# A change to a kernel

A Trainium2 kernel in raw Bass. Each change is traced through the code before it is run; then its result is given, and at the end why.

## The inputs

From the reference program:

~~~python
kernel_name = 'mk_gps_d1_gnn_r32_d39d21'
~~~

The reference program's inputs, by name, type and shape:

~~~text
x: float32 [3125, 256]
src: int32 [50000]
dst: int32 [50000]
edge_weight: float32 [50000]
L0_gnn_weight_l: float32 [256, 256]
L0_gnn_bias_l: float32 [256]
L0_gnn_weight_r: float32 [256, 256]
L0_gnn_bias_r: float32 [256]
L0_mix_wq: float32 [256, 256]
L0_mix_wk: float32 [256, 256]
L0_mix_wv: float32 [256, 256]
L0_mix_wo: float32 [256, 256]
L0_mix_bo: float32 [256]
L0_mix_ln_k_g: float32 [64]
L0_mix_ln_k_b: float32 [64]
L0_mix_ln_v_g: float32 [64]
L0_mix_ln_v_b: float32 [64]
L0_ffn_gate_w: float32 [256, 16]
L0_ffn_gate_b: float32 [16]
L0_ffn_w1: float32 [16, 256, 512]
L0_ffn_b1: float32 [16, 512]
L0_ffn_w2: float32 [16, 512, 256]
L0_ffn_b2: float32 [16, 256]
L0_ffn_gamma: float32 [256]
L0_ffn_beta: float32 [256]
~~~

## The kernel

This version passes the check below. Parts that the changes do not touch are left out, as marked.

~~~python
import itertools
from contextlib import ExitStack
import numpy as np
import concourse.bass as bass
from concourse import mybir
ALU = mybir.AluOpType
ACT = mybir.ActivationFunctionType
AX_X = mybir.AxisListType.X
F32 = mybir.dt.float32
I32 = mybir.dt.int32
U32 = mybir.dt.uint32
BF16 = mybir.dt.bfloat16
FP16 = mybir.dt.float16
P = 128
N = 3125
D = 256
DC = D // P
NT = -(-N // P)
TAIL = N - (NT - 1) * P
HEAD = 64
NE = 16
FF = 512
FC = FF // P
EPS = 1e-5
E = 50000
EP = 125
EC = E // EP
PARTS = (40, 60, 100, 100, 100)
PN = len(PARTS)
HB = 10
# ... lines 31 to 37 stand in the diff
LAST_HALF = [2 - (EP * n <= (2 * g - 1) * P) for n, g in zip(PARTS, GROUPS)]
GT, JT = sum(GROUPS), sum(PAIRS)
NGM, NPM, CWM = max(GROUPS), max(PAIRS), max(CODES)
RING, RSP = 16, 8
BIAS16 = 8192.0
assert sum(PARTS) == EC and all(n % HB == 0 for n in PARTS) and HB % 2 == 0 and CWM <= 512 and NPM <= P
TB = 5
TI = NT // TB
CAP = 3328
DUMMY = NE * CAP
TRASH = DUMMY + P
ZROWS = TRASH + 2 * P
# ... lines 50 to 52 left out
K_CAP, K_VAL, K_TR, K_COL, K_END = 896, 912, 912 + NT, 912 + 3 * NT, 914 + 3 * NT
NMAX = max(PARTS)
H_TRI, H_ONE, H_ROW, H_END = 0, P, 2 * P, 2 * P + 512
def packed_table():
    h = np.zeros((P, H_END), np.float32)
    h[:, H_TRI:H_TRI + P] = np.arange(P)[:, None] < np.arange(P)[None, :]
    h[:, H_ONE:H_ONE + P] = 1
    h[:, H_ROW:H_ROW + 512] = np.repeat(np.arange(256), 2)
    top = (h.view(np.uint32) >> 16).astype(np.uint16)
    return np.ascontiguousarray(top).view(np.float32)
def constant_table():
    p = np.arange(P)[:, None]
    q = np.arange(P)[None, :]
    same = p // HEAD == q // HEAD
    c = np.zeros((P, K_END), np.float32)
    c[:, K_ID:K_ID + P] = p == q
    c[:, K_TRI:K_TRI + P] = p < q
    c[:, K_ONE:K_ONE + P] = 1
    c[:, K_CEN:K_CEN + P] = (p == q) - same / HEAD
    c[:, K_MSK:K_MSK + P] = same
    c[:, K_IOTA:K_IOTA + 256] = np.arange(256)
    c[:, K_CAP:K_CAP + NE] = np.arange(NE) * CAP
    real = p + P * np.arange(NT)[None, :] < N
# ... lines 76 to 82 stand in the diff
    def cut(self, shape, dt=F32):
        size = 2 if dt in (BF16, FP16) else 4
        n = int(np.prod(shape))
        words = -(-n * size // 4)
        assert self.at + words <= self.words, (self.at, words, self.words)
        v = self.tensor[:, self.at:self.at + words]
        self.at += words
        if dt != F32:
            v = v.bitcast(dt)
        v = v[:, 0:n]
        if len(shape) == 2:
            v = v.rearrange("p (a b) -> p a b", a=shape[0])
        elif len(shape) == 3:
            v = v.rearrange("p (a b c) -> p a b c", a=shape[0], b=shape[1])
        return v
# ... lines 98 to 108 left out
    def link(self, ins, apart=False):
        self.n += 1
        ins.then_inc(self.sem, 1)
        self.eng.wait_ge(self.sem, self.base + self.n)
        if apart:
            self.eng.nop(nofuse=True)
# ... lines 115 to 126 left out
class Phase:
# ... lines 128 to 130 left out
    def sb(self, name, shape, dt=F32):
        return self.ctx.enter_context(self.nc.sbuf_tensor(name, [P] + shape, dt))
    def sem(self, name):
        self.used.append(self.nc.alloc_semaphore(f"{self.tag}_{name}"))
# ... lines 135 to 159 left out
def halves(k, g):
    return range(LAST_HALF[k] if g == GROUPS[k] - 1 else 2)
LANDINGS = [list(itertools.accumulate(len(halves(k, g)) for k in range(PN) for g in range(GROUPS[k]) if (G0[k] + g) % RING == r))
            for r in range(RING)]
def work_pieces(k):
    return (3 * (PARTS[k + 1] // HB) + 3 if k + 1 < PN else 0) + (SORT_STEPS if k + 2 < PN else 0)
# ... lines 166 to 168 left out
def edge_stage(nc, m):
    with ExitStack() as ctx:
        ph = Phase(nc, ctx, "edge")
        e = slice(0, EP)
        a = Arena(m.W1, NE * DC * FF)
        wq_sb, wk_sb, wv_sb, wo_sb, wr_sb, wl = (a.cut([DC, D]) for _ in range(6))
        kg_sb, kb_sb, vg_sb, vb_sb = a.cut([HEAD]), a.cut([HEAD]), a.cut([1]), a.cut([1])
        wkv, woT = a.cut([DC, 2 * D]), a.cut([DC, D])
        src_i, dst_i, ew_i, t_i, u_i = (a.cut([EC], I32) for _ in range(5))
        packed = a.cut([H_END], BF16)
        onehot = a.cut([NT * NMAX], BF16)
# ... lines 180 to 186 stand in the diff
        tri_h, ones_h = packed[:, H_TRI:H_TRI + P], packed[:, H_ONE:H_ONE + P]
        iota2 = packed[:, H_ROW:H_ROW + 512].rearrange("p (a b) -> p a b", b=2)
# ... lines 189 to 201 stand in the diff
        ends_i, over, quad = ph.sb("end_int", [NT], I32), ph.sb("is_past", [NT]), ph.sb("quad", [3])
        slot, slot_i, slot_j, slot_f = ph.sb("slot", [NMAX]), ph.sb("slot_i", [NMAX], I32), ph.sb("slot_j", [NMAX], I32), ph.sb("slot_f", [NMAX])
        bias_rows = ph.sb("bias_rows", [D])
# ... lines 205 to 211 stand in the diff
        s = {n: ph.sem(n) for n in names.split()}
        x_in, h_stored, landed = ph.sems("x_in", TI), ph.sems("h_stored", TB), ph.sems("landed", RING)
        w_total = 16 * 14
        pair_tile = [m.bank[b][:, 0:D] for b in (0, 1, 7)]
        place_bank = m.bank[2:4]
        b_kv, b_acc, b_misc = m.bank[4], m.bank[5], m.bank[6]
        b_ks, b_vs = m.bank[5][:, D:D + P], m.bank[5][:, D + P:D + P + DC]
        b_mixed, b_weff, b_mix = m.bank[2], m.bank[3], (m.bank[4], m.bank[6])
        b_t, b_h = m.bank[0:2], m.bank[4:6]
        block = ctx.enter_context(nc.Block())
        @block.sync
        def _(sp):
            for to, of in ((src_i, m.src), (dst_i, m.dst)):
                sp.dma_start(to[e, :], of.rearrange("(p t) -> p t", p=EP)).then_inc(s["edges"], 16)
            sp.wait_ge(s["cleared"], 1)
# ... lines 227 to 235 left out
            for k in range(PN):
                for g in range(GROUPS[k]):
                    G = G0[k] + g
                    sp.wait_ge(landed[G % RING], 16 * LANDINGS[G % RING][G // RING])
                    sp.sem_inc(s["arrived"], 1)
                    if BACK <= G and G - BACK + RING < GT:
                        kb = max(q for q in range(PN) if G0[q] <= G - BACK)
                        if G - BACK == G0[kb]:
                            sp.wait_ge(s["tabled"], kb + 1)
                        done = sp.value_load(rows[0:1, kb, 2, G - BACK - G0[kb]:G - BACK - G0[kb] + 1], min_val=1, max_val=JT)
                        sp.wait_ge(s["paired"], done)
                        sp.sem_inc(s["free"], 1)
                    for x in range(NE) if k == PN - 1 else ():
                        if W1_FIRST + x * (GROUPS[k] - 1 - W1_FIRST) // (NE - 1) != g:
# ... lines 250 to 255 left out
        def _(pool):
            G = nc.gpsimd
            for t in range(NT):
                if t % TB == 0:
                    pool.wait_ge(s["norm_ready"], t // TB + 1)
                wait(pool, s["xt_psum"], t - TB)
                G.tensor_scalar(xn[:, t % 6, :], m.Y[:, t, :], rstd[:, t:t + 1], shift[:, t:t + 1], ALU.mult,
                                ALU.add).then_inc(s["xn_ready"], 1)
            for k in range(TB):
                pool.wait_ge(h_stored[k], 16 * TI)
            for k in range(PN):
                pool.wait_ge(s["index_ready"], k + 1)
                pool.nop(nofuse=True)
                for g in range(GROUPS[k]):
                    g_all = G0[k] + g
                    wait(pool, s["free"], g_all - RING + 1)
                    for h in halves(k, g):
                        G.indirect_dma_start(m.fetched[:, g_all % RING, h, :], None, m.h_table,
                                             bass.IndirectOffsetOnAxis(ap=index[:, k % 2, g, h:h + 1], axis=0)).then_inc(landed[g_all % RING], 16)
        @block.scalar
        def _(act):
            A = nc.scalar
            act.dma_start(ew_i.bitcast(F32)[e, :], m.ew.rearrange("(p t) -> p t", p=EP)).then_inc(s["edges"], 16)
            act.dma_start(packed.bitcast(F32), m.consts[:, K_END:K_END + H_END // 2]).then_inc(s["packed"], 16)
            act.dma_start(m.C[:, :], m.consts[:, 0:K_END]).then_inc(s["consts"], 16)
            act.dma_start(wl[:, :, :], chunked(m.wl)).then_inc(s["wl_loaded"], 16)
            for to, of in ((wk_sb, m.wk), (wv_sb, m.wv), (wo_sb, m.wo), (wq_sb, m.wq), (wr_sb, m.wr)):
                act.dma_start(to[:, :, :], chunked(of)).then_inc(s["w_loaded"], 16)
            for to, of in ((kg_sb, m.kg), (kb_sb, m.kb)):
                act.dma_start(to[:, :], of.unsqueeze(0).to_broadcast([P, HEAD])).then_inc(s["w_loaded"], 16)
# ... lines 286 to 291 stand in the diff
                act.wait_ge(s["var_ready"], g + 1)
                A.activation(rstd[:, g * TB:(g + 1) * TB], mv[:, g * TB:(g + 1) * TB, 1], ACT.Sqrt,
                             bias=eps_x[:, :]).then_inc(s["rooted"], 1)
            def copy_t(t):
                act.wait_ge(s["xt_psum"], t + 1)
                A.copy(m.xnT[:, t, :], b_t[t % 2][:, 0:D]).then_inc(s["xt_ready"], 1)
            def copy_h(t):
                act.wait_ge(s["h_psum"], t + 1)
                wait(act, h_stored[t % TB], 16 * (t // TB))
                A.copy(hs[:, t % TB, 0, :], b_h[t % 2][:, 0:D]).then_inc(s["h_ready"], 1)
                A.activation(hs[:, t % TB, 1, :], b_h[t % 2][:, 0:D], ACT.Copy, scale=-1.0).then_inc(s["h_ready"], 1)
            take_root(0)
            for t in range(NT):
                if t % TB == 3 and t // TB + 1 < TI:
                    take_root(t // TB + 1)
                copy_t(t)
                if t:
                    copy_h(t - 1)
            copy_h(NT - 1)
            act.wait_ge(s["prepared"], 1)
# ... lines 312 to 330 stand in the diff
                A.activation(squares[:, :], b_kv[:, :], ACT.Square).then_inc(s["squared"], 1)
# ... lines 332 to 337 stand in the diff
                if J + LEAD < JT:
                    spread_weights(J + LEAD)
                if (i := tile_at(J, KV_FIRST + 1, KV_EVERY)) is not None:
                    square(i)
                if (i := tile_at(J, KV_FIRST + 3, KV_EVERY)) is not None:
                    kv_root(i)
                if J == FOLD + 4:
                    act.wait_ge(s["mixed_psum"], 1)
                    A.activation(mixed[:, :, :], b_mixed[:, :].rearrange("p (c d) -> p c d", c=DC), ACT.Copy,
                                 scale=1.0 / N).then_inc(s["mixed_ready"], 1)
        shown_at, counted_at, numbered_at = {}, {}, {}
        @block.vector
        def _(dve):
            V = nc.vector
            c = Chain(dve, s["link"])
            buckets = [dve.alloc_register(f"bucket{u}") for u in range(8)]
            col = m.C[:, K_COL:K_COL + 1]
            def stats(g):
                dve.wait_ge(x_in[g], 32 if g == TI - 1 else 16)
                for t in range(g * TB, (g + 1) * TB):
                    V.bn_stats(st6[:, t, :], m.Y[:, t, :]).then_inc(s["stats"], 1)
                for t in range(g * TB, (g + 1) * TB):
                    dve.wait_ge(s["stats"], t + 1)
                    last = V.bn_aggr(mv[:, t, :], st6[:, t, :])
                last.then_inc(s["var_ready"], 1)
            def factors(g):
                at = slice(g * TB, (g + 1) * TB)
                dve.wait_ge(s["rooted"], g + 1)
                c.link(V.reciprocal(rstd[:, at], rstd[:, at]))
                V.scalar_tensor_tensor(shift[:, at], mv[:, at, 0], -1.0, rstd[:, at], ALU.mult, ALU.mult).then_inc(s["norm_ready"], 1)
            def edges_of(k):
                return slice(COL0[k], COL0[k] + PARTS[k])
# ... lines 370 to 372 left out
            def count_part(k):
                n = PARTS[k]
                hot, run = hot_of(k)
                twos = [EP, NT, n // 2, 2]
                V.tensor_tensor(hot.rearrange("p b (q r) -> p b q r", r=2),
                                in_pairs(bucket[e, edges_of(k)]).unsqueeze(1).to_broadcast(twos),
                                iota2[e, 0:NT, :].unsqueeze(2).to_broadcast(twos), ALU.is_equal).then_inc(s["counted"], 1)
                yield
                dve.wait_ge(s["counted"], k + 1)
                for b in range(NT):
                    last = V.tensor_tensor_scan(run[:, b, :], hot[:, b, :], hot[:, b, :], 0.0, ALU.add, ALU.max)
                    if b % 5 == 4 and b < NT - 1:
                        yield
                c.link(last)
            def order_part(k):
                dve.wait_ge(s["summed"], k + 1)
                sums = [b_misc[:, at:at + NT * HB].rearrange("p (b t) -> p b t", b=NT) for at in (0, NT * HB)]
# ... lines 390 to 392 left out
                c.link(V.tensor_tensor(base[:, :], ends[:, :], total[:, :], ALU.subtract))
                c.link(V.tensor_copy(ends_i[:, :], ends[:, :]))
                c.link(V.scalar_tensor_tensor(base[:, :], base[:, :], 1.0, before[:, :], ALU.subtract, ALU.add))
            def slots_of(k):
                n = PARTS[k]
                hot, run = hot_of(k)
                by_slot = chosen_slot[e, 0:NT * n].rearrange("p (t b) -> p t b", b=NT)
                for b in range(NT):
                    last = V.scalar_tensor_tensor(by_slot[:, :, b], run[:, b, :], base[e, b:b + 1], hot[:, b, :], ALU.add, ALU.mult)
                    if b % 5 == 4 and b < NT - 1:
                        yield
                c.link(last)
                yield
                c.link(V.tensor_reduce(slot[e, 0:n], by_slot, AX_X, ALU.add))
                yield
                c.link(V.tensor_copy(slot_i[e, 0:n], slot[e, 0:n]))
# ... lines 409 to 416 stand in the diff
                last = slice(0, NT - 1)
                c.link(V.tensor_scalar(over[:, last], floor[:, last], col, None, ALU.is_le))
                c.link(V.tensor_reduce(quad[:, 2:3], over[:, last], AX_X, ALU.add))
                c.link(V.scalar_tensor_tensor(quad[:, 2:3], quad[:, 2:3], float(J0[k] + 1), col, ALU.add, ALU.add))
                c.link(V.tensor_tensor(floor[:, :], floor[:, :], m.iota[:, 0:NT], ALU.add))
                c.link(V.tensor_scalar(over[:, last], floor[:, last], col, None, ALU.is_lt))
                c.link(V.tensor_reduce(quad[:, 0:1], over[:, last], AX_X, ALU.add))
                V.scalar_tensor_tensor(quad[:, 1:2], col, float(G0[k] + 1), quad[:, 0:1], ALU.add, ALU.subtract).then_inc(s["quad_ready"], 1)
            def keep_rows(k):
# ... lines 426 to 486 stand in the diff
                if j % 8 == 0:
                    dve.wait_ge(s["tabled"], k + 1)
                    dve.load(buckets, rows[0:1, k, 0, j:j + 8])
                at = dve.snap(buckets[j % 8], min_val=0, max_val=NT - 1)
                dve.wait_ge(s["paired"], J + 1)
                wait(dve, s["added"], J)
                wait(dve, s["mix_added"], mixes)
                tile = m.Y[:, bass.ds(at, 1), :]
                V.tensor_tensor(tile, tile, pair_tile[J % 3].unsqueeze(1), ALU.add).then_inc(s["added"], 1)
            def add_mix(i, J):
                dve.wait_ge(s["mix_psum"], i + 1)
# ... lines 498 to 504 left out
            def scale_kv(i):
# ... lines 506 to 508 left out
                V.scalar_tensor_tensor(kv[:, :].rearrange("p (h d) -> p h d", d=HEAD),
                                       b_kv[:, :].rearrange("p (h d) -> p h d", d=HEAD), float(HEAD) ** 0.5,
                                       rs[:, :].unsqueeze(2).to_broadcast([P, 8, HEAD]),
                                       ALU.mult, ALU.mult).then_inc(s["kv_ready"], 1)
            def fold_kv():
                dve.wait_ge(s["kv_used"], NT)
                dve.wait_ge(s["w_loaded"], w_total)
                heads = lambda v: v.rearrange("p (h d) -> p h d", d=HEAD)
                kg2, kb2 = (v[:, :].unsqueeze(1).to_broadcast([P, 2, HEAD]) for v in (kg_sb, kb_sb))
                c.link(V.tensor_copy(vsum[:, :], b_vs))
                for h in range(DC):
                    k_sum = t2[:, h, 0:HEAD]
                    V.tensor_tensor(k_sum, b_ks[:, h * HEAD:(h + 1) * HEAD], kg_sb[:, :], ALU.mult)
                    c.link(V.tensor_tensor(heads(t1[:, h, :]), heads(b_acc[:, h * P:(h + 1) * P]), kg2, ALU.mult))
                    V.scalar_tensor_tensor(k_sum, kb_sb[:, :], float(N), k_sum, ALU.mult, ALU.add)
                    c.link(V.scalar_tensor_tensor(heads(t1[:, h, :]), kb2, vsum[:, h:h + 1], heads(t1[:, h, :]), ALU.mult, ALU.add))
                    c.link(V.tensor_scalar(k_sum, k_sum, vb_sb[:, :], None, ALU.mult))
                    c.link(V.scalar_tensor_tensor(heads(t1[:, h, :]), heads(t1[:, h, :]), vg_sb[:, :],
                                                  k_sum.unsqueeze(1).to_broadcast([P, 2, HEAD]), ALU.mult, ALU.add))
                    last = V.tensor_tensor(kvT[:, h, :], t1[:, h, :], m.mask, ALU.mult)
                last.then_inc(s["kv_folded"], 1)
            def window_work(k):
                if k + 1 < PN:
                    for q in range(PARTS[k + 1] // HB):
                        yield from show(k + 1, q)
                        shown_at[k + 1, q] = now
                        yield
                if k + 2 < PN:
                    yield from count_part(k + 2)
                    counted_at[k + 2] = now
                    yield
                if k + 1 < PN:
                    yield from read_table(k + 1)
                    yield
                if k + 2 < PN:
                    order_part(k + 2)
                    yield
                    pair_numbers(k + 2)
                    numbered_at[k + 2] = now
                    yield
                    yield from slots_of(k + 2)
                    yield
                    keep_rows(k + 2)
                    yield
            now = -1
            V.memset(m.Y[:, NT - 1, :], 0.0).then_inc(s["cleared"], 1)
            V.memset(zero_h[:, :], 0.0)
            V.memset(eps_kv[:, :], HEAD * EPS)
            c.link(V.memset(eps_x[:, :], EPS))
            dve.wait_ge(s["edges"], 48)
            c.link(V.tensor_scalar(u_i[e, :], src_i[e, :], 7, None, ALU.logical_shift_right))
            c.link(V.tensor_copy(bucket[e, :], u_i[e, :]))
            dve.wait_ge(s["packed"], 16)
            for _ in count_part(0):
                pass
            stats(0)
            order_part(0)
            factors(0)
            stats(1)
            slots = slots_of(0)
            for _ in range(5):
                next(slots)
            factors(1)
            for _ in slots:
                pass
            stats(2)
            dve.wait_ge(s["consts"], 16)
            encode(edges_of(0))
            factors(2)
            for q in range(PARTS[0] // HB):
                for _ in show(0, q):
                    pass
                if q + 3 < TI:
                    stats(q + 3)
                    factors(q + 3)
            pair_numbers(0)
            for _ in read_table(0):
                pass
            encode(slice(COL0[1], EC))
            keep_rows(0)
            for _ in count_part(1):
# ... lines 590 to 592 left out
            for _ in slots_of(1):
                pass
            keep_rows(1)
            for k in range(PN):
                work, pieces, done = window_work(k), work_pieces(k), 0
                for j in range(PAIRS[k]):
# ... lines 599 to 602 left out
                    while done < min(pieces, -(-(j + 1) * pieces // (PAIRS[k] - 4))):
# ... lines 604 to 624 left out
        def _(pe):
            T = nc.tensor
            arrive = [pe.alloc_register(f"arrive{u}") for u in range(8)]
            def sum_counts(k):
# ... lines 629 to 631 left out
                for at, w in ((0, tri_h), (NT * HB, ones_h)):
                    for q in range(n // HB):
                        last = T.matmul(b_misc[:, at:at + NT * HB].rearrange("p (b t) -> p b t", b=NT), w[e, :],
                                        hot[:, :, q * HB:(q + 1) * HB], start=(q == 0), stop=(q == n // HB - 1))
# ... lines 636 to 641 left out
            def open_places(k):
                wait(pe, s["table"], k)
                for h in range(2):
                    T.matmul(place_bank[h][:, 0:CODES[k]], zero_h[:, 0:P], zero_h[:, 0:CODES[k]], start=True, stop=False)
            def close_places(k):
                for h in range(2):
                    last = T.matmul(place_bank[h][:, 0:CODES[k]], zero_h[:, 0:P], zero_h[:, 0:CODES[k]], start=False, stop=True)
                last.then_inc(s["closed"], 1)
            def place(k, q, lo, hi):
                B = B0[k] + q
                if q == 0 and lo == 0:
                    open_places(k)
                pe.wait_ge(s["shown"], B + 1)
                cols = codes[e, B % 2, 0:HB * CODES[k]].rearrange("p (q c r) -> p q c r", q=HB // 2, r=2)
                for n in range(lo, hi):
                    for h in range(2):
                        last = T.matmul(place_bank[h][:, 0:CODES[k]], rowhot[e, B % 2, n // 2, h * P:(h + 1) * P, n % 2],
                                        cols[:, n // 2, :, n % 2], start=False, stop=False)
                if hi == HB:
                    last.then_inc(s["placed"], 1)
                    if q == PARTS[k] // HB - 1:
                        close_places(k)
            def turn(t):
                pe.wait_ge(s["xn_ready"], t + 1)
                wait(pe, s["xt_ready"], t - 1)
                for x in range(DC):
                    last = T.transpose(b_t[t % 2][:, x * P:(x + 1) * P], xn[:, t % 6, x * P:(x + 1) * P], m.ident)
                last.then_inc(s["xt_psum"], 1)
            def project(t):
                pe.wait_ge(s["xt_ready"], t + 1)
# ... lines 672 to 675 left out
                last.then_inc(s["h_psum"], 1)
            pe.wait_ge(s["packed"], 16)
            sum_counts(0)
            pe.wait_ge(s["consts"], 16)
            pe.wait_ge(s["wl_loaded"], 16)
            for t in range(NT):
# ... lines 682 to 684 left out
                if t in (19, 24):
                    place(0, (t - 19) // 5, 0, HB)
            project(NT - 1)
            place(0, 2, 0, HB)
            place(0, 3, 0, HB)
            turn_rows(0)
            sum_counts(1)
            pe.wait_ge(s["w_loaded"], w_total)
# ... lines 693 to 704 left out
            def keys(i):
                if i == 0:
                    T.matmul(b_acc[:, :], zero_h[:, 0:P], zero_h[:, :], start=True, stop=False)
# ... lines 708 to 711 left out
            def accumulate(i):
# ... lines 713 to 723 left out
                if done:
                    last = T.matmul(b_acc[:, :], zero_h[:, 0:P], zero_h[:, :], start=False, stop=True)
# ... lines 726 to 733 left out
            def add_pair(k, j):
                J = J0[k] + j
                if j == 0:
                    pe.wait_ge(s["tabled"], k + 1)
                if j % 8 == 0:
                    pe.load(arrive, rows[0:1, k, 1, j:j + 8])
                arrivals = pe.snap(arrive[j % 8], min_val=1, max_val=GT)
                at = pe.snap((arrivals + (RING - 1)) & (RING - 1), min_val=0, max_val=RING - 1)
                pe.wait_ge(s["arrived"], pe.snap(arrivals & 511, min_val=1, max_val=GT))
                pe.wait_ge(s["spread_made"], 2 * (J + 1))
                wait(pe, s["added"], J - 2)
                for h in range(2):
                    last = T.matmul(pair_tile[J % 3], spread[:, J % RSP, h, :],
                                    m.fetched[:, bass.ds(at, 1), h, :].rearrange("p a d -> p (a d)"), start=(h == 0), stop=(h == 1))
                last.then_inc(s["paired"], 1)
            for k in range(PN):
                for j in range(PAIRS[k]):
# ... lines 751 to 754 left out
                    for q in range(PARTS[k + 1] // HB) if k + 1 < PN else ():
                        if J == shown_at[k + 1, q] + 1:
                            place(k + 1, q, 0, HB // 2)
                        if J == shown_at[k + 1, q] + 2:
                            place(k + 1, q, HB // 2, HB)
# ... lines 760 to 783 left out
def route_stage(nc, m):
    with ExitStack() as ctx:
        ph = Phase(nc, ctx, "route")
        gate, gate_b = ph.sb("gate_w", [DC, NE]), ph.sb("gate_b", [NE])
        st6, mv, rstd, eps = ph.sb("rt_stats", [TB, 6]), ph.sb("rt_mean_var", [TB, 2]), ph.sb("rt_rstd", [NT]), ph.sb("rt_eps", [1])
        root = ph.sb("rt_root", [TB])
        shift_x, zs, zT = ph.sb("rt_shift", [NT]), ph.sb("z_slots", [3, D]), ph.sb("zT_slots", [2, D])
        logit, top, top_at = ph.sb("logits", [TB, NE]), ph.sb("top8", [TB, 8]), ph.sb("top8_at", [TB, 8], U32)
        top_f, chosen = ph.sb("top_f", [TB, 2]), ph.sb("chosen", [NT, 2, NE])
        both, seen = ph.sb("both_onehots", [TB, NE], BF16), ph.sb("seen", [NE], BF16)
        tri_h, ones_h = ph.sb("tri_bf16", [P], BF16), ph.sb("ones_bf16", [P], BF16)
        new, pos, pick = ph.sb("newly_seen", [NE]), ph.sb("positions", [TB, NE]), ph.sb("picked", [TB, 2, NE])
        row_i = ph.sb("scatter_row", [NT, 2], I32)
        b1_rows, zeros = ph.sb("b1_rows", [P]), ph.sb("zeros", [D])
        n_i, n_j, n_f, tiles = ph.sb("n_i", [NE], I32), ph.sb("n_j", [NE], I32), ph.sb("n_f", [NE]), ph.sb("tiles", [NE])
        tile_end, shift = ph.sb("tile_end", [NE]), ph.sb("region_shift", [NE])
        over, ex_f, row_f, valid = ph.sb("over", [MT, NE]), ph.sb("expert_f", [MT]), ph.sb("row_f", [MT]), ph.sb("valid", [MT])
        pad_i = ph.sb("pad_row", [NE], I32)
        fid, ex2 = ph.sb("fetch_f", [NT, 2]), ph.sb("exp_gap", [NT])
        picked2 = over[:, 0:2 * NT, :]
        names = ("params w2_in var_ready rooted link cleared norm_ready z_ready zT_psum zT_ready z_kept logit_psum logit_read "
# ... lines 805 to 809 left out
        def _(sp):
            sp.dma_start(gate[:, :, :], m.gate_w.rearrange("(c p) e -> p c e", p=P)).then_inc(s["params"], 16)
            sp.dma_start(gate_b[:, :], m.gate_b.unsqueeze(0).to_broadcast([P, NE])).then_inc(s["params"], 16)
            sp.dma_start(b1_rows[0:NE * FC, :], m.b1.rearrange("e (c f) -> (e c) f", f=P)).then_inc(s["params"], 16)
            sp.dma_start(m.b2_rows[0:NE, :], m.b2).then_inc(s["params"], 16)
            sp.dma_start(m.gamma_b[:, :], m.gamma.unsqueeze(0).to_broadcast([P, D])).then_inc(s["params"], 16)
            sp.dma_start(m.beta_b[:, :], m.beta.unsqueeze(0).to_broadcast([P, D])).then_inc(s["params"], 16)
            for e in range(NE):
                sp.dma_start(m.w2_sb[:, e, :, :], m.w2[e].rearrange("(c p) d -> p c d", p=P)).then_inc(s["w2_in"], 16)
            sp.wait_ge(s["cleared"], 1)
            sp.dma_start(m.routed[DUMMY:DUMMY + P, :], zeros[:, :]).then_inc(s["pads"], 16)
            sp.wait_ge(s["pads_ready"], 1)
            for e in range(NE):
                row = sp.value_load(pad_i[0:1, e:e + 1], min_val=0, max_val=DUMMY - P)
                sp.dma_start(m.routed[bass.ds(row, P), :], zeros[:, :]).then_inc(s["pads"], 16)
# ... lines 825 to 828 left out
        def _(pool):
            for t in range(NT):
# ... lines 831 to 833 left out
                for r in range(2):
                    nc.gpsimd.indirect_dma_start(m.routed, bass.IndirectOffsetOnAxis(ap=row_i[:, t, r:r + 1], axis=0),
# ... lines 836 to 838 left out
        def _(act):
            A = nc.scalar
            def take_root(i):
                act.wait_ge(s["var_ready"], i + 2)
                A.activation(root[:, :], mv[:, :, 1], ACT.Sqrt, bias=eps[:, :]).then_inc(s["rooted"], 1)
            def normalise(i, k):
# ... lines 845 to 847 left out
                A.activation(zs[:, k % 3:k % 3 + 1, :], m.Y[:, bass.ds(t, 1), :], ACT.Identity, bias=shift_x[:, bass.ds(t, 1)],
                             scale=rstd[:, bass.ds(t, 1)]).then_inc(s["z_ready"], 1)
                act.wait_ge(s["z_ready"], t + 1)
                A.copy(m.Z[:, bass.ds(t, 1), :], zs[:, k % 3:k % 3 + 1, :]).then_inc(s["z_kept"], 1)
            def copy_t(i, k):
# ... lines 853 to 855 left out
                A.copy(zT[:, k % 2, :], b_t[k % 2][:, 0:D]).then_inc(s["zT_ready"], 1)
            def body(i):
                act.wait_ge(s["norm_ready"], i + 1)
# ... lines 859 to 871 left out
            A.copy(m.b1_cols[:, :], b_b[:, 0:NE * FC]).then_inc(s["z_kept"], 1)
            act.wait_ge(s["gap_ready"], 1)
            A.activation(ex2[:, :], m.share[:, :, 1], ACT.Exp).then_inc(s["gap_exp"], 1)
        @block.tensor
        def _(pe):
# ... lines 877 to 895 left out
            def rank(i):
# ... lines 897 to 899 left out
                for k in range(TB - 1):
                    T.matmul(b_r[:, (k + 1) * NE:TB * NE], ones_h[:, :], both[:, k:k + 1, :].to_broadcast([P, TB - 1 - k, NE]),
# ... lines 902 to 917 left out
        def _(dve):
            V = nc.vector
            c = Chain(dve, s["link"])
            V.memset(zeros[:, :], 0.0).then_inc(s["cleared"], 1)
            V.memset(eps[:, :], EPS).then_inc(s["var_ready"], 1)
# ... lines 923 to 925 left out
            def variances(i):
# ... lines 927 to 931 left out
                last.then_inc(s["var_ready"], 1)
            def factors(i):
                dve.wait_ge(s["rooted"], i + 1)
                c.link(V.reciprocal(root[:, :], root[:, :]))
                V.tensor_copy(rstd[:, bass.ds(i * TB, TB)], root[:, :])
                V.scalar_tensor_tensor(shift_x[:, bass.ds(i * TB, TB)], mv[:, :, 0], -1.0, root[:, :], ALU.mult,
                                       ALU.mult).then_inc(s["norm_ready"], 1)
# ... lines 939 to 943 left out
            def choose(i):
                at = bass.ds(i * TB, TB)
                dve.wait_ge(s["logit_psum"], i * TB + TB)
                V.tensor_tensor(logit[:, :, :], b_l[:, 0:TB * NE].rearrange("p (t e) -> p t e", e=NE),
                                gate_b[:, :].unsqueeze(1).to_broadcast([P, TB, NE]), ALU.add).then_inc(s["logit_read"], 1)
# ... lines 949 to 1024 left out
            V.tensor_tensor(m.share[:, :, 1], m.share[:, :, 1], m.share[:, :, 0], ALU.subtract).then_inc(s["gap_ready"], 1)
# ... lines 1026 to 1032 left out
def expert_stage(nc, m):
    UN = 4
    with ExitStack() as ctx:
        ph = Phase(nc, ctx, "expert")
# ... lines 1037 to 1059 left out
        def _(sp):
            def load(i, k):
                j = i * UN + k
                row = sp.value_load(m.tile_row_i[0:1, bass.ds(j, 1)], min_val=0, max_val=DUMMY)
                wait(sp, s["zT_psum"], j - 1)
                sp.dma_start(z[:, k % 2, :], m.routed[bass.ds(row, P), :]).then_inc(loaded[k % 2], 16)
            step(load)(sp)
        @block.scalar
        def _(act):
            def stage_w1(i, k):
# ... lines 1070 to 1072 left out
                nc.scalar.copy(w1_now[:, k % 2:k % 2 + 1, :, :].rearrange("p a c f -> p a (c f)"),
                               m.w1_sb[:, bass.ds(expert, 1), :, :].rearrange("p a c f -> p a (c f)")).then_inc(s["w1_staged"], 1)
# ... lines 1075 to 1085 left out
            def store(i, k):
                j = i * UN + k
                act.wait_ge(s["y_ready"], j + 1)
                act.dma_start(m.expert_out[bass.ds(j * P, P), :], y[:, k % 2, :]).then_inc(stored[k % 2], 16)
# ... lines 1090 to 1102 left out
        def _(pool):
# ... lines 1104 to 1107 left out
        def _(pe):
# ... lines 1109 to 1148 left out
        def _(dve):
# ... lines 1150 to 1166 left out
def combine_stage(nc, m):
    with ExitStack() as ctx:
        ph = Phase(nc, ctx, "combine")
# ... lines 1170 to 1173 left out
        s = {n: ph.sem(n) for n in "link eps_ready var_ready rooted centred result tail_out mix_staged mixT_psum mixT_ready diagonal_ready sum_psum".split()}
# ... lines 1175 to 1178 left out
        def _(sp):
            def store(i, k):
                t = i * TB + k
                sp.wait_ge(s["result"], t + 1)
                sp.dma_start(m.out[bass.ds(t * P, P), :], o[:, k, :]).then_inc(stored[k], 16)
# ... lines 1184 to 1196 left out
        def _(pool):
            for t in range(NT):
                k = t % TB
                wait(pool, s["sum_psum"], t - TB + 1)
                for r in range(2):
                    nc.gpsimd.indirect_dma_start(got[:, k, r, :], None, m.expert_out,
                                                 bass.IndirectOffsetOnAxis(ap=m.fetch_i[:, t, r:r + 1], axis=0)).then_inc(landed[k], 16)
        @block.scalar
        def _(act):
            A = nc.scalar
            def stage_mix(i, k):
                t = i * TB + k
                wait(act, s["mixT_psum"], t - last_use(k, 2, TB) + 1)
                A.copy(mix_now[:, k % 2:k % 2 + 1, :], m.mix[:, bass.ds(t, 1), :]).then_inc(s["mix_staged"], 1)
            def copy_mix(i, k):
# ... lines 1212 to 1214 left out
                A.copy(mixT[0:NE, k % 2, :], b_mT[k % 2][0:NE, 0:P]).then_inc(s["mixT_ready"], 1)
                for r in range(2):
                    last = A.activation(diagonal[:, k % 2, r * P:(r + 1) * P], m.ident, ACT.Copy,
                                        scale=m.share[:, bass.ds(t, 1), r:r + 1].rearrange("p a b -> p (a b)"))
                last.then_inc(s["diagonal_ready"], 1)
            def take_root(i, k):
                act.wait_ge(s["var_ready"], i * TB + k + 1)
                A.activation(root[:, k, :], mv[:, k, 1:2], ACT.Sqrt, bias=eps[:, :]).then_inc(s["rooted"], 1)
# ... lines 1223 to 1235 left out
        def _(pe):
# ... lines 1237 to 1261 left out
        def _(dve):
# ... lines 1263 to 1265 left out
            def stats(i, k):
                dve.wait_ge(s["sum_psum"], i * TB + k + 1)
                c.link(V.bn_stats(st6[:, k, :], b_sum[k][:, 0:D]), apart=True)
                V.bn_aggr(mv[:, k, :], st6[:, k, :]).then_inc(s["var_ready"], 1)
            def finish(i, k):
                t = i * TB + k
                dve.wait_ge(s["rooted"], t + 1)
                c.link(V.reciprocal(root[:, k, :], root[:, k, :]))
                V.scalar_tensor_tensor(y[:, k, :], b_sum[k][:, 0:D], mv[:, k, 0:1], m.gamma_b[:, :], ALU.subtract,
                                       ALU.mult).then_inc(s["centred"], 1)
                dve.wait_ge(s["centred"], t + 1)
                wait(dve, stored[k], i * 16)
                V.scalar_tensor_tensor(o[:, k:k + 1, :], y[:, k:k + 1, :], root[:, k, :], m.Y[:, bass.ds(t, 1), :],
                                       ALU.mult, ALU.add).then_inc(s["result"], 1)
# ... lines 1280 to 1292 left out
    m.x, m.src, m.dst, m.ew, m.consts, m.out = x, src, dst, ew, consts, out
# ... lines 1294 to 1301 left out
        ph = Phase(nc, ctx, "whole")
# ... lines 1303 to 1305 left out
        m.center, m.mask, m.iota = m.C[:, K_CEN:K_CEN + P], m.C[:, K_MSK:K_MSK + P], m.C[:, K_IOTA:K_IOTA + 256]
        m.Y = ph.sb("nodes", [NT, D])
        m.W1 = ph.sb("w1_all", [NE * DC * FF])
# ... lines 1309 to 1343 left out
~~~

## The check

Each version is built for the chip and then run in the instruction-level simulator with its race detector on. The run must end, and the outputs must be finite and agree with the reference within bounds. A version can fail by a data race, a semaphore race, a deadlock, NaN or inf, wrong values, a read of memory that it has not written, or a refusal by the build. The simulator fills memory that was never written with NaN and refuses most reads of bytes that still belong to an earlier tile.

## Change 1, to the kernel above

~~~diff
--- before.py
+++ after.py
@@ -31,7 +31,7 @@
 COL0 = [sum(PARTS[:k]) for k in range(PN)]
 GROUPS = [-(-EP * n // (2 * P)) for n in PARTS]
 PAIRS = [g + NT - 1 for g in GROUPS]
-CODES = [g + 3 * j for g, j in zip(GROUPS, PAIRS)]
+CODES = [4 * g for g in GROUPS]
 G0 = [sum(GROUPS[:k]) for k in range(PN)]
 J0 = [sum(PAIRS[:k]) for k in range(PN)]
 B0 = [c // HB for c in COL0]
@@ -76,7 +76,8 @@
     c[:, K_VAL:K_VAL + NT] = real
     c[:, K_TR:K_TR + 2 * NT] = np.stack([(1 - real) * (TRASH + p), (1 - real) * (TRASH + P + p)], 2).reshape(P, 2 * NT)
     c[:, K_COL:K_COL + 2] = p + P * np.arange(2)
-    return np.concatenate([c, packed_table()], 1)
+    numbers = np.broadcast_to(np.arange(NT * P) - NT * P // 2, (P, NT * P)).astype(np.float16)
+    return np.concatenate([c, packed_table(), np.ascontiguousarray(numbers).view(np.float32)], 1)
 class Arena:
     def __init__(self, tensor, words, at=0):
         self.tensor, self.words, self.at = tensor, words, at
@@ -180,7 +181,7 @@
         fold = Arena(m.W1, NE * DC * FF, a.at)
         running, chosen_slot = a.cut([NT * NMAX]), a.cut([NT * NMAX])
         st6, mv, rstd, shift = a.cut([NT, 6]), a.cut([NT, 2]), a.cut([NT]), a.cut([NT])
-        bucket, row_of, pair_of, group_of = (a.cut([EC], BF16) for _ in range(4))
+        bucket, row_of, group_of = (a.cut([EC], BF16) for _ in range(3))
         code = a.cut([4 * EC], BF16)
         squares, kv = a.cut([2 * D]), a.cut([2 * D])
         kvT, t1, t2, mixed = fold.cut([DC, P]), fold.cut([DC, P]), fold.cut([DC, P]), fold.cut([DC, D])
@@ -189,13 +190,13 @@
         code_bits = code.bitcast(mybir.dt.int16).rearrange("p (f t) -> p f t", f=4)
         code = code.rearrange("p (f t) -> p f t", f=4)
         rowhot, codes = ph.sb("onehot_row", [2, HB // 2, 256, 2], BF16), ph.sb("column_codes", [2, HB // 2 * CWM * 2], BF16)
-        hot_g, hot_p = ph.sb("onehot_group", [HB // 2 * NGM * 2], BF16), ph.sb("onehot_pair", [HB // 2 * NPM * 2], BF16)
+        hot_g, iota_w = ph.sb("onehot_group", [HB // 2 * NGM * 2], BF16), ph.sb("node_numbers", [NT * P], FP16)
         spread, bits = ph.sb("spread", [RSP, 2, P]), ph.sb("slot_bits", [2, CWM], I32)
         rest = Arena(m.W2, NE * FC * D, m.edge_words)
-        index, pairs = rest.cut([2 * NGM * 2], I32), rest.cut([2 * 3 * 2 * NPM])
+        index, fields = rest.cut([2 * NGM * 2], I32), rest.cut([2 * 3 * 2 * NGM])
         index = index.rearrange("p (w g h) -> p w g h", w=2, h=2)
-        pairs = pairs.rearrange("p (w x h j) -> p w x h j", w=2, x=3, h=2)
-        part_bits, zero_h = rest.cut([2, 2, NPM], I32), rest.cut([512], BF16)
+        fields = fields.rearrange("p (w x h g) -> p w x h g", w=2, x=3, h=2)
+        part_bits, zero_h = rest.cut([2, 2, NGM], I32), rest.cut([512], BF16)
         rows, weff = ph.sb("pair_rows", [PN, 3, P], I32), ph.sb("mixed_weight", [DC, D])
         eps_x, eps_kv = ph.sb("eps_x", [1]), ph.sb("eps_kv", [1])
         before, total, ends, base, floor = (ph.sb(n, [NT]) for n in ("prefix", "bucket_total", "bucket_end", "slot_base", "end_group"))
@@ -205,7 +206,7 @@
         ssum, root, rs, vsum = ph.sb("kv_sum", [8]), ph.sb("kv_root", [8]), ph.sb("kv_scale", [8]), ph.sb("v_sum", [DC])
         xn = m.fetched[:, 0:3, :, :].rearrange("p a h d -> p (a h) d")
         hs = m.fetched[:, 3:3 + TB, :, :]
-        names = ("consts packed edges cleared wl_loaded w_loaded stats var_ready rooted norm_ready xn_ready xt_psum xt_ready h_psum "
+        names = ("consts packed numbers edges cleared wl_loaded w_loaded stats var_ready rooted norm_ready xn_ready xt_psum xt_ready h_psum "
                  "h_ready counted summed quad_ready quad_psum tabled shown placed closed table index_ready link act_link "
                  "arrived free paired added spread_made prepared prep_read kv_psum squared reduced kv_rooted kv_ready "
                  "kv_used kv_folded mixed_psum mixed_ready weff_psum weff_ready mix_psum mix_added w1_in")
@@ -286,6 +287,7 @@
             for to, of in ((vg_sb, m.vg), (vb_sb, m.vb)):
                 for half in range(2):
                     act.dma_start(to[half * HEAD:(half + 1) * HEAD, :], of.unsqueeze(1)).then_inc(s["w_loaded"], 16)
+            act.dma_start(iota_w[:, :].bitcast(F32), m.consts[:, K_END + H_END // 2:K_END + H_END // 2 + NT * P // 2]).then_inc(s["numbers"], 16)
             for t, of in enumerate((m.bl, m.br, m.bo)):
                 act.dma_start(bias_rows[t:t + 1, :], of.unsqueeze(0)).then_inc(s["w_loaded"], 16)
             def take_root(g):
@@ -312,19 +314,29 @@
             A.copy(wkv[:, 0, :], m.bank[4][:, :]).then_inc(s["prep_read"], 1)
             A.copy(wkv[:, 1, :], m.bank[5][:, :]).then_inc(s["prep_read"], 1)
             A.copy(woT[:, :, :], m.bank[7][:, :].rearrange("p (c d) -> p c d", c=DC)).then_inc(s["prep_read"], 1)
+            place_of = [act.alloc_register(f"group{u}") for u in range(8)]
+            bucket_of = [act.alloc_register(f"spread_bucket{u}") for u in range(8)]
             def spread_weights(J):
                 k = max(q for q in range(PN) if J0[q] <= J)
                 j = J - J0[k]
                 if j == 0:
+                    act.wait_ge(s["tabled"], k + 1)
                     act.wait_ge(s["table"], k + 1)
+                if j % 8 == 0:
+                    act.load(place_of, rows[0:1, k, 1, j:j + 8])
+                    act.load(bucket_of, rows[0:1, k, 0, j:j + 8])
+                g = act.snap(place_of[j % 8], min_val=G0[k] + 1, max_val=G0[k] + GROUPS[k])
+                g = act.snap(g - (G0[k] + 1), min_val=0, max_val=GROUPS[k] - 1)
+                b = act.snap(bucket_of[j % 8], min_val=0, max_val=NT - 1)
                 wait(act, s["paired"], J - RSP + 1)
+                numbers = iota_w[:, :].rearrange("p (b r) -> p b r", b=NT)[:, bass.ds(b, 1), :]
+                field = lambda x, h: fields[:, k % 2, x, h, bass.ds(g, 1)]
+                to = lambda h: spread[:, J % RSP, h:h + 1, :]
                 for h in range(2):
-                    A.activation(spread[:, J % RSP, h, :], m.iota[:, 0:P], ACT.Square, scale=-1.0,
-                                 bias=pairs[:, k % 2, 0, h, j:j + 1]).then_inc(s["act_link"], 1)
+                    A.activation(to(h), numbers, ACT.Square, scale=-1.0, bias=field(0, h)).then_inc(s["act_link"], 1)
                 for h in range(2):
                     act.wait_ge(s["act_link"], 2 * J + h + 1)
-                    A.activation(spread[:, J % RSP, h, :], spread[:, J % RSP, h, :], ACT.Relu,
-                                 scale=pairs[:, k % 2, 2, h, j:j + 1], bias=pairs[:, k % 2, 1, h, j:j + 1]).then_inc(s["spread_made"], 1)
+                    A.activation(to(h), to(h), ACT.Relu, scale=field(2, h), bias=field(1, h)).then_inc(s["spread_made"], 1)
             def square(i):
                 act.wait_ge(s["kv_psum"], i + 1)
                 wait(act, s["reduced"], i)
@@ -332,6 +344,7 @@
             def kv_root(i):
                 act.wait_ge(s["reduced"], i + 1)
                 A.activation(root[:, :], ssum[:, :], ACT.Sqrt, bias=eps_kv[:, :]).then_inc(s["kv_rooted"], 1)
+            act.wait_ge(s["numbers"], 16)
             for J in range(LEAD):
                 spread_weights(J)
             for J in range(JT):
@@ -409,8 +422,7 @@
                 c.link(V.tensor_scalar(slot_j[e, 0:n], slot_i[e, 0:n], 255, None, ALU.bitwise_and))
                 V.tensor_copy(row_of[e, edges_of(k)], slot_j[e, 0:n])
                 c.link(V.tensor_scalar(slot_i[e, 0:n], slot_i[e, 0:n], 8, None, ALU.logical_shift_right))
-                V.tensor_copy(group_of[e, edges_of(k)], slot_i[e, 0:n])
-                c.link(V.tensor_tensor(pair_of[e, edges_of(k)], slot_i[e, 0:n], bucket[e, edges_of(k)], ALU.add))
+                c.link(V.tensor_copy(group_of[e, edges_of(k)], slot_i[e, 0:n]))
             def pair_numbers(k):
                 c.link(V.tensor_scalar(ends_i[:, :], ends_i[:, :], 8, None, ALU.logical_shift_right))
                 c.link(V.tensor_copy(floor[:, :], ends_i[:, :]))
@@ -426,61 +438,62 @@
                 dve.wait_ge(s["quad_psum"], k + 1)
                 V.tensor_copy(rows[0:1, k, :, :], b_misc[0:1, 0:3 * P].rearrange("p (r j) -> p r j", r=3)).then_inc(s["tabled"], 1)
             def encode(at):
-                c.link(V.tensor_scalar(t_i[e, at], ew_i[e, at], 31, None, ALU.logical_shift_right))
-                V.tensor_scalar(t_i[e, at], t_i[e, at], float(NT * P), BIAS16, ALU.mult, ALU.add)
-                c.link(V.tensor_scalar(u_i[e, at], ew_i[e, at], 127, 7, ALU.bitwise_and, ALU.logical_shift_left))
-                V.tensor_tensor(code_bits[e, 0, at], t_i[e, at], dst_i[e, at], ALU.add)
-                c.link(V.scalar_tensor_tensor(u_i[e, at], src_i[e, at], 127, u_i[e, at], ALU.bitwise_and, ALU.bitwise_or))
-                c.link(V.tensor_scalar(t_i[e, at], ew_i[e, at], 7, 16383, ALU.logical_shift_right, ALU.bitwise_and))
-                V.tensor_scalar(code_bits[e, 1, at], u_i[e, at], BIAS16, None, ALU.add)
-                c.link(V.tensor_scalar(code_bits[e, 2, at], t_i[e, at], BIAS16, None, ALU.add))
-                c.link(V.tensor_scalar(t_i[e, at], ew_i[e, at], 21, 1023, ALU.logical_shift_right, ALU.bitwise_and))
-                c.link(V.tensor_scalar(code_bits[e, 3, at], t_i[e, at], BIAS16, None, ALU.add))
+                w, t, u, f = ew_i[e, at], t_i[e, at], u_i[e, at], code_bits[e, :, at]
+                V.tensor_scalar(u, w, 17, 1 << 13, ALU.logical_shift_right, ALU.bitwise_and)
+                c.link(V.tensor_scalar(t, w, 31, None, ALU.logical_shift_right))
+                c.link(V.tensor_scalar(t, t, float(NT * P), BIAS16, ALU.mult, ALU.add))
+                c.link(V.tensor_tensor(t, t, dst_i[e, at], ALU.add))
+                V.tensor_tensor(f[:, 0], t, u, ALU.add)
+                c.link(V.tensor_scalar(u, w, 16, 3 << 12, ALU.logical_shift_right, ALU.bitwise_and))
+                V.tensor_scalar(t, w, 14, 16383, ALU.logical_shift_right, ALU.bitwise_and)
+                c.link(V.scalar_tensor_tensor(u, src_i[e, at], 4095, u, ALU.bitwise_and, ALU.bitwise_or))
+                V.tensor_scalar(f[:, 2], t, BIAS16, None, ALU.add)
+                c.link(V.tensor_scalar(f[:, 1], u, BIAS16, None, ALU.add))
+                c.link(V.tensor_scalar(t, w, 16383, None, ALU.bitwise_and))
+                c.link(V.tensor_scalar(f[:, 3], t, BIAS16, None, ALU.add))
             def in_pairs(v):
                 return v.rearrange("p (q r) -> p q r", r=2)
             def show(k, q):
-                B, ng, np_, cw = B0[k] + q, GROUPS[k], PAIRS[k], CODES[k]
+                B, ng, cw = B0[k] + q, GROUPS[k], CODES[k]
                 at, hb = slice(COL0[k] + q * HB, COL0[k] + (q + 1) * HB), HB // 2
                 wait(dve, s["shown"], B)
                 wait(dve, s["placed"], B - 1)
                 hg = hot_g[e, 0:HB * ng].rearrange("p (q c r) -> p q c r", q=hb, r=2)
-                hp = hot_p[e, 0:HB * np_].rearrange("p (q c r) -> p q c r", q=hb, r=2)
                 cols = codes[e, B % 2, 0:HB * cw].rearrange("p (q c r) -> p q c r", q=hb, r=2)
                 rows_at = in_pairs(row_of[e, at])
-                V.tensor_tensor(hg, iota2[e, 0:ng, :].unsqueeze(1).to_broadcast([EP, hb, ng, 2]),
-                                in_pairs(group_of[e, at]).unsqueeze(2).to_broadcast([EP, hb, ng, 2]), ALU.is_equal)
-                c.link(V.tensor_tensor(hp, iota2[e, 0:np_, :].unsqueeze(1).to_broadcast([EP, hb, np_, 2]),
-                                       in_pairs(pair_of[e, at]).unsqueeze(2).to_broadcast([EP, hb, np_, 2]), ALU.is_equal))
-                V.tensor_tensor(cols[:, :, 0:ng, :], hg, in_pairs(code[e, 0, at]).unsqueeze(2).to_broadcast([EP, hb, ng, 2]), ALU.mult)
-                yield
-                for f in range(3):
-                    V.tensor_tensor(cols[:, :, ng + f * np_:ng + (f + 1) * np_, :], hp,
-                                    in_pairs(code[e, 1 + f, at]).unsqueeze(2).to_broadcast([EP, hb, np_, 2]), ALU.mult)
+                c.link(V.tensor_tensor(hg, iota2[e, 0:ng, :].unsqueeze(1).to_broadcast([EP, hb, ng, 2]),
+                                       in_pairs(group_of[e, at]).unsqueeze(2).to_broadcast([EP, hb, ng, 2]), ALU.is_equal))
+                for f in range(4):
+                    V.tensor_tensor(cols[:, :, f * ng:(f + 1) * ng, :], hg,
+                                    in_pairs(code[e, f, at]).unsqueeze(2).to_broadcast([EP, hb, ng, 2]), ALU.mult)
+                    if f == 1:
+                        yield
                 yield
                 for x in range(hb):
                     last = V.tensor_tensor(rowhot[e, B % 2, x, :, :], iota2[e, 0:256, :],
                                            rows_at[:, x:x + 1, :].to_broadcast([EP, 256, 2]), ALU.is_equal)
                 last.then_inc(s["shown"], 1)
             def read_table(k):
-                ng, np_, cw, w = GROUPS[k], PAIRS[k], CODES[k], k % 2
+                ng, cw, w = GROUPS[k], CODES[k], k % 2
                 dve.wait_ge(s["closed"], k + 1)
                 for h in range(2):
                     last = V.tensor_scalar(bits[:, h, 0:cw], place_bank[h][:, 0:cw].bitcast(I32), 16, None, ALU.logical_shift_right)
                 c.link(last)
+                c.link(V.tensor_scalar(bits[:, :, 0:cw], bits[:, :, 0:cw], BIAS16, BIAS16, ALU.max, ALU.subtract))
                 yield
-                V.tensor_scalar(index[:, w, 0:ng, :].rearrange("p g h -> p h g"), bits[:, :, 0:ng], BIAS16, BIAS16, ALU.max,
-                                ALU.subtract).then_inc(s["index_ready"], 1)
-                c.link(V.tensor_scalar(bits[:, :, ng:cw], bits[:, :, ng:cw], BIAS16, BIAS16, ALU.max, ALU.subtract))
+                f0, f1, f2, f3 = (bits[:, :, f * ng:(f + 1) * ng] for f in range(4))
+                src_g, abs_g, neg_g = (fields[:, w, x, :, 0:ng] for x in range(3))
+                low, high = part_bits[:, 0, :, 0:ng], part_bits[:, 1, :, 0:ng]
+                V.tensor_scalar(index[:, w, 0:ng, :].rearrange("p g h -> p h g"), f0, 8191, None, ALU.bitwise_and).then_inc(s["index_ready"], 1)
+                c.link(V.tensor_scalar(high, f1, 4095, None, ALU.bitwise_and))
+                V.tensor_scalar(low, f0, 13, 30, ALU.logical_shift_right, ALU.logical_shift_left)
+                c.link(V.tensor_scalar(src_g, high, float(NT * P // 2), None, ALU.subtract))
+                V.tensor_scalar(high, f1, 12, 28, ALU.logical_shift_right, ALU.logical_shift_left)
+                c.link(V.scalar_tensor_tensor(low, f2, 14, low, ALU.logical_shift_left, ALU.bitwise_or))
                 yield
-                f0, f1, f2 = (bits[:, :, ng + f * np_:ng + (f + 1) * np_] for f in range(3))
-                src_p, abs_p, neg_p = (pairs[:, w, x, :, 0:np_] for x in range(3))
-                low, high = part_bits[:, 0, :, 0:np_], part_bits[:, 1, :, 0:np_]
-                V.tensor_scalar(low, f0, 7, None, ALU.logical_shift_right)
-                c.link(V.tensor_scalar(high, f0, 127, None, ALU.bitwise_and))
-                V.tensor_copy(src_p, high)
-                c.link(V.scalar_tensor_tensor(low, f1, 7, low, ALU.logical_shift_left, ALU.bitwise_or))
-                c.link(V.scalar_tensor_tensor(abs_p.bitcast(I32), f2, 21, low, ALU.logical_shift_left, ALU.bitwise_or))
-                V.tensor_scalar(neg_p, abs_p, -1.0, None, ALU.mult).then_inc(s["table"], 1)
+                c.link(V.tensor_tensor(high, high, f3, ALU.bitwise_or))
+                c.link(V.tensor_tensor(abs_g.bitcast(I32), high, low, ALU.bitwise_or))
+                V.tensor_scalar(neg_g, abs_g, -1.0, None, ALU.mult).then_inc(s["table"], 1)
             mixes = 0
             def add(k, j):
                 J = J0[k] + j
~~~

### Trace

1. The hunks in order:
   - `CODES` becomes 4*GROUPS.
   - `constant_table` gains 3200 fp16 numbers, which are 1600 words.
   - `pair_of` is dropped, so later `a` cuts move down.
   - `hot_p` goes and `iota_w` (FP16) arrives. `pairs` becomes `fields`, and `part_bits` shrinks.
   - A semaphore `numbers` and its DMA on ACT are added.
   - `spread_weights` loads registers from `rows` and reads `fields` and `iota_w` at dynamic offsets.
   - `slots_of` loses the `pair_of` op.
   - `encode` repacks the bits.
   - `show` and `read_table` work per group.

2. Sizes. GROUPS = 20, 30, 49, 49, 49 and PAIRS = 44, 54, 73, 73, 73. CODES falls from 152, 192, 268 to 80, 120, 196, so CWM = 196. In `rest`, `fields` takes 588 words against 876 and `part_bits` 196 against 292. The `a` arena loses 200 words. Outside the arenas, `iota_w` adds 6400 bytes, `hot_p` frees 1460, `codes` frees 40*72 = 2880 and `bits` frees 8*72 = 576. The net is +1484 bytes per partition. The total cannot be formed, because the whole-kernel allocations are among the left-out lines. A small risk stays.

3. The packing. Does every weight bit survive? `f[:, 0]` = 8192 + 3200*sign + dst + 8192*bit30, at most 22708. Its payload without the bias is at most 6324 + 8192, and 6324 < 8192, so `& 8191` and `>> 13` separate the two. `f[:, 1]` holds src in bits 0 to 11 (3124 < 4096) and weight bits 28 and 29 at positions 12 and 13. `f[:, 2]` holds bits 14 to 27 and `f[:, 3]` bits 0 to 13. The largest is 16383 + 8192 = 24575, below 0x7F80, so each int16 is a finite bf16. At 8192 = 0x2000 the exponent is 64, so none is subnormal. Products with a 0/1 one-hot and a one-term sum in fp32 PSUM are exact.

4. Decoding in `read_table`. `bits` is shifted, linked, debiased, linked. `low` takes f0>>13<<30, then ORs f2<<14. `high` is first f1&4095, read by `src_g`, linked; then f1>>12<<28, then ORed with f3 and with `low`. This gives bits 30, 28-29, 14-27 and 0-13, the whole magnitude. An unlinked op is always followed by a linked one before its result is read: `low` by the `src_g` link, the second `high` by the link on `low`. VectorE is strict FIFO according to the Trainium skill (TensorE page), and the link waits for a later instruction on that queue. Empty slots give index 0, `src_g` = -1600, magnitude 0.

5. Ordering in `encode`. `u` is unlinked, but the next linked op covers it. `t` is linked three times before `f[:, 0]` reads it. Then `V.tensor_tensor(f[:, 0], t, u, ALU.add)` is unlinked, and the next instruction overwrites `u`. Can that write overtake the read? It is a write after a read on one engine. The Trainium skill's VectorE page warns that a read after a write without a semaphore is stale, but it also says that the next op does not start until the pipe empties, so the earlier op has consumed its inputs. The value is safe; whether the detector wants an edge there is the remaining doubt. The later `t` rewrites follow a link after their readers.

6. The new spread formula. Bucket 0 has numbers -1600..-1473, bucket 12 -64..63, bucket 24 1472..1599; all are integers that fp16 holds exactly. Square gives (src - number)^2 after both are shifted by 1600. Relu(-w*d² + w) is w at d = 0 and 0 for |d| ≥ 1. Edges of the group in another bucket have |d| ≥ 1 for all 128 columns, so dropping the per-pair mask loses nothing. Empty slots give 0.

7. Registers. Row 0 is the bucket that `add` reads; row 1 is G0+1+group, because `quad[:, 1:2]` is col + G0+1 - quad0. For part 0, j = 0 gives bucket 0, group 0. At j = 43, all 24 values floor+b are at most 19+23 = 42 < 43, so bucket 24, group 19. Both are within the `snap` bounds. The load at j = 40 reads columns 40..47 of 128; at j = 72 it reads 72..79. All are written by `keep_rows`.

8. Does the new `tabled` wait close a cycle? ACT waits for `tabled` k+1 and `table` k+1. For k = 0, DVE runs `read_table(0)`, then `keep_rows(0)`, which needs PE's `turn_rows(0)`; PE issues it after `place(0, 3, 0, HB)`, which needs `shown`, made before. Nothing in that chain needs ACT's spread work. For k = 1 `keep_rows(1)` precedes the windows, and for k ≥ 2 it is in window k-2, before `read_table(k)` in window k-1. The `tabled` wait also orders ACT's register loads behind the DVE write.

9. Buffer reuse. `fields[k%2]` is rewritten by `read_table(k+2)` in window k+1. By then DVE has done part k's last `add`, which waited for `paired`, which waited for `spread_made`, so ACT's reads are over. `place_bank` for k+1 is opened after `table`, later than all `bits` reads. `hot_g` is rewritten only after `wait(dve, s["shown"], B)`.

10. Yields. `show` yields at f == 1 and after the loop, two as before, and `window_work` adds one: 3 per block. `read_table` yields twice plus one: 3. `work_pieces` agrees.

11. `iota_w`. The DMA fills 1600 words from column 989+384 = 1373 to 2973 under its own semaphore, and ACT waits for `numbers` 16 before the first spread. `w_total` is unaffected: the DMA does not increment `w_loaded`. The words viewed as fp32 are finite, since no fp16 exponent is 31. The declared width of `consts` stands in left-out lines. ACT takes fp16 in and writes fp32 `spread`; both APs are [P, 1, 128], and bias and scale are [P, 1].

12. The forecast is a pass. The riskiest new access is ACT's register-indexed read of `fields` and `iota_w`, closed by `act.wait_ge(s["tabled"], k + 1)` beside the `table` and `numbers` waits. Residual doubts are the adjacent rewrite of `u` in `encode` and the 1484 extra bytes.

Verdict before the run: it passes the check (chance of passing: 77 in 100).

### Result

The version failed with a data race.

~~~text
RaceCondition: Single-core race (core 0)
WRITE(w1_all) without proper synchronization with prior op READ(w1_all) which is DVE instruction #108, but this WRITE is only synchronized with DVE instructions through #107.
Prior Instruction I-21295 : DVE TensorTensor wait:S[edge_link]>=20 out=[dt.int16@w1_all_set+28444:[[32768, 125], [1, 40]]] in=[dt.int32@w1_all_set+5938:[[16384, 125], [1, 40]], dt.int32@w1_all_set+6338:[[16384, 125], [1, 40]]] op=AluOpType.add 
Current Instruction I-21296 : DVE TensorScalarPtr out=[dt.int32@w1_all_set+6338:[[16384, 125], [1, 40]]] in=[dt.int32@w1_all_set+5538:[[16384, 125], [1, 40]], 16, 12288] op0=AluOpType.logical_shift_right reverse0=False op1=AluOpType.bitwise_and reverse1=False apply_transpose=False is_tensor_scalar_addr=False is_scalar_tensor_tensor=False is_tensor_tensor_scan=False negate_second_output=False  update:S[edge_link]++1
~~~

## Trying a fix

Step 5 left this doubt open. I-21295, DVE #108, reads `u` at 6338 for `f[:, 0]`; I-21296 rewrites it, synchronized only through #107. The reader needs its own link. The other printed rewrites of `t`, `high`, `low` and `hot_g` already follow one.

~~~diff
--- before.py
+++ after.py
@@ -444,5 +444,5 @@
                 c.link(V.tensor_scalar(t, t, float(NT * P), BIAS16, ALU.mult, ALU.add))
                 c.link(V.tensor_tensor(t, t, dst_i[e, at], ALU.add))
-                V.tensor_tensor(f[:, 0], t, u, ALU.add)
+                c.link(V.tensor_tensor(f[:, 0], t, u, ALU.add))
                 c.link(V.tensor_scalar(u, w, 16, 3 << 12, ALU.logical_shift_right, ALU.bitwise_and))
                 V.tensor_scalar(t, w, 14, 16383, ALU.logical_shift_right, ALU.bitwise_and)
~~~

The link makes VectorE wait for the increment of the `f[:, 0]` add before `u` is rewritten, so the reported pair is ordered. It adds one count to the chain in each `encode` call, and the chain tracks that count itself. No space is added and no other engine waits on it. The remaining risk is a later fault that this early stop hid, such as ACT's register-indexed reads of `fields` and `iota_w`. Chance of passing: 85 in 100.

The patched version passed the check.

The patched version passed the check, so the read and the rewrite of `u` are now ordered for it; it was not run on a chip. The wait cures the fault. One slip in the cause: `hot_g` is rewritten behind `wait(dve, s["shown"], B)`, not behind a link. That no other engine waits on the chain's count rests partly on left-out lines.

## Why change 1 failed

The deciding rule comes from the message: queue order on DVE does not order a read before a later write of the same bytes; a wait on a semaphore that covers the reader, or an explicit drain, has to stand between. The writer's own link waits only after the writer is issued. Before the change, a linked write of `u_i` stood between the unlinked reader of `t_i` and the next write of `t_i`.

Whether a chip is harmed is unclear (not run). The VectorE page measures stale reads after writes; it says that the next op waits for the pipe to empty, but also that one which is not held starts earlier.

The trace in hindsight. Step 5 named the exact pair and then let it pass: "The value is safe; whether the detector wants an edge there is the remaining doubt." It took the pipe drain as ordering for the value and left the check's own rule open. The VectorE page it relied on calls the drain "not a data-visibility fence" and adds that an instruction not held starts earlier; the operands of both instructions start at partition 0, so nothing printed shows the second to be held.

Step 12 listed "the adjacent rewrite of `u`" as a residual doubt, below a register-indexed read that was already ordered. The patched version passed with that read unchanged. Step 5 holds on the later `t` rewrites: both have a link after their readers.

To carry over. When a change reorders raw same-engine Vector instructions that share scratch buffers, check for every overwrite that a semaphore wait covering each earlier reader, or an explicit drain, is issued before it; a link on the overwriting instruction itself comes too late.
